# A change to a kernel

A Trainium2 kernel in raw Bass. Each change is traced through the code before it is run; then its result is given, and at the end why.

## The kernel

This version passes the check below. Parts that the changes do not touch are left out, as marked.

~~~python
import math
from contextlib import ExitStack
import concourse.bass as bass
from concourse import mybir
F32 = mybir.dt.float32
F32R = mybir.dt.float32r
U32 = mybir.dt.uint32
I32 = mybir.dt.int32
BF16 = mybir.dt.bfloat16
ALU = mybir.AluOpType
ACT = mybir.ActivationFunctionType
AX = mybir.AxisListType
P = 128
TOP_K = 4
EPS = 1e-5
HEAD_DIM = 64
def wait_alone(eng, sem, count):
    eng.wait_ge(sem, count)
    eng.nop(nofuse=True)
def flat(ap):
    names = " ".join("abcd"[:len(ap.shape) - 1])
    return ap.rearrange(f"p {names} -> p ({names})")
def spread(ap, axis, shape):
    return ap.unsqueeze(axis).to_broadcast(shape)
def wait(eng, sem, count):
    if isinstance(count, int) and count <= 0:
        return
    eng.wait_ge(sem, count)
def xattn_moe_kernel(nc, x, ctx, Wq1, Wk1, Wv1, Wq2, Wk2, Wv2, alpha_attn, Wout, bout,
                     gate_w, w1, w3, w2, out):
    B, S, D = x.shape
    INNER = Wq1.shape[1]
    E, _, I = w1.shape
    KT = D // P
    ST = S // P
    PAIRS = INNER // P
    STEPS = 2 * PAIRS
    PROJS = 6 * INNER * KT // 512
    LOWS = PROJS * 2 // 3
    SCALE = HEAD_DIM ** -0.5
    TOKENS = B * S
    TT = TOKENS // P
    GROUP = 2 * P
    REGION = TOKENS + GROUP
    ROW = D + 4
    GROUPS = TOKENS * TOP_K // GROUP + E
    MOST = TOKENS // GROUP
    DUMP = TOKENS * TOP_K
    PIECE = KT * INNER
    LOADS = 8
    TC = -(-GROUPS // P)
    assert S == 2 * P and D == 2 * P and INNER == 4 * P and I == P and B >= 4 and B % 4 == 0
    assert math.frexp(SCALE)[0] == 0.5
    assert GROUPS % LOADS == 0 and GROUPS >= 3 * LOADS
    ROUTER_STEPS = 20
    x_rows = nc.dram_tensor("x_rows", [E * REGION + E * GROUP, ROW], F32, kind="Internal").ap()
    y_rows = nc.dram_tensor("y_rows", [DUMP + 2 * E * GROUP, D], F32, kind="Internal").ap()
    mid_rows = nc.dram_tensor("mid_rows", [TOKENS, D], F32, kind="Internal").ap()
    group_table = nc.dram_tensor("group_table", [2, TC * P], I32, kind="Internal").ap()
    with ExitStack() as stack:
        def sb(name, shape, dt=F32, stack=stack):
            return stack.enter_context(nc.sbuf_tensor(name, shape, dt))
        def ps(name, shape, dt=F32, stack=stack):
            return stack.enter_context(nc.psum_tensor(name, shape, dt))
        def sem(name):
            return stack.enter_context(nc.semaphore(name))
        PROJ = [Wq2, Wk2, Wv2, Wk1, Wq1, Wv1]
        wgu_hi = sb("wgu_hi", [P, E, KT, 2, I], F32R)
        wdn_hi = sb("wdn_hi", [P, E, D], F32R)
# ... lines 70 to 72 left out
        ident = sb("ident", [P, P])
        before = sb("before", [P, P], BF16)
# ... lines 75 to 124 left out
            slotf = small("slotf", [P, ST, TOP_K])
            slot_i = small("slot_i", [P, ST, TOP_K], I32)
        with ExitStack() as later:
            late_slots = [sb(f"late_slot{i}", [P, PIECE], stack=later)[:, :] for i in range(E // 2 + E // 4)]
            wgu_lo = sb("wgu_lo", [P, E, KT, 2, I], F32R, later)
            wdn_lo = sb("wdn_lo", [P, E, D], F32R, later)
            wgu = [wgu_hi, wgu_lo]
            wdn = [wdn_hi, wdn_lo]
            xg = [sb(f"xg{i}", [P, 2, ROW], stack=later) for i in range(LOADS)]
            xgT = [[sb(f"xgT_hi{i}", [P, 2, KT, P], F32R, later), sb(f"xgT_lo{i}", [P, 2, KT, P], F32R, later)]
                   for i in range(2)]
            gated = [sb(f"gated{i}", [P, 2, I], stack=later) for i in range(2)]
            actT = [[sb(f"actT_hi{i}", [P, 2, P], F32R, later), sb(f"actT_lo{i}", [P, 2, P], F32R, later)]
                    for i in range(2)]
            y_out = [sb(f"y_out{i}", [P, 2, D], stack=later) for i in range(4)]
            plan = lambda name, shape, dt=F32: sb(name, shape, dt, later)
            count = plan("count", [P, E])
            over = plan("over", [P, E, MOST])
            ngroups = plan("ngroups", [P, E])
# ... lines 144 to 158 left out
            p_av = ps("p_av", [P, 2 * S], stack=a)
            p_x = ps("p_x", [P, 2 * S], stack=a)
        p_xt = ps("p_xt", [P, 2, 2, KT, P])
        p_gu = ps("p_gu", [P, 2, 2, 2 * I])
        p_at = ps("p_at", [P, 2, 512])
        p_y = ps("p_y", [P, 2, 2, D])
        sems = {}
        def new(*names):
            for n in names:
                sems[n] = sem(n)
            return [sems[n] for n in names] if len(names) > 1 else sems[names[0]]
        LATE_SLOTS = len(late_slots)
# ... lines 171 to 177 left out
        xg_in = [sem(f"xg_in{i}") for i in range(LOADS)]
        y_sent = [sem(f"y_sent{i}") for i in range(4)]
        y_back = [sem(f"y_back{i}") for i in range(4)]
        out_stored = [sem(f"out_stored{i}") for i in range(4)]
        consts_set, al_set, early_hi, early_lo, middle_hi, late_lo, gate_t, gate_hi, gate_lo = new(
            "consts_set", "al_set", "early_hi", "early_lo", "middle_hi", "late_lo", "gate_t", "gate_hi", "gate_lo")
# ... lines 184 to 196 left out
        xg_t, xgT_hi, xgT_lo, gu_done, tanh_done, gate_step, act_set, act_t, actT_hi, actT_lo, down_done, y_set = new(
            "xg_t", "xgT_hi_set", "xgT_lo_set", "gu_done", "tanh_done", "gate_step", "act_set", "act_t",
            "actT_hi_set", "actT_lo_set", "down_done", "y_set")
# ... lines 200 to 206 left out
        def gate_up_source(e, slot):
            v = slot.rearrange("p (e k g i) -> p e k g i", e=2, k=KT, g=2)
            return [(v[:, :, :, g, :], w[e:e + 2].rearrange("e (k p) i -> p e k i", p=P))
                    for g, w in enumerate((w1, w3))]
        def down_source(e, slot):
            return [(slot.rearrange("p (e n) -> p e n", e=4), w2[e:e + 4].rearrange("e p n -> p e n"))]
        EARLY = len(PROJ)
        QUERIES = (0, 4)
        LOAD_ORDER = (0, 1, 4, 3, 5, 2)
# ... lines 216 to 228 left out
        MIDDLE = len(middle)
# ... lines 230 to 236 left out
        LATE = len(late)
        def arrived(pieces, slots, n):
            return 16 * sum(len(pieces[m][1]) for m in range(n % slots, n + 1, slots))
        def norm1(b):
            return 1 if isinstance(b, int) and b == 0 else 2 * b
        def norm2(b, cur):
            return 2 * b + 1 if cur else 2 * b
        N_CONST = 3
        EARLY_BEFORE = {0: (0, 1, 2), 3: (3,), 2: (4,), 8: (5,)}
        MIDDLE_BEFORE = {0: {9: 0, 10: 1, 1: 2, 4: 3}, 1: {3: 8, 8: 9, 9: 10, 1: 11}}
        MIDDLE_STEPS = {3: 4, 4: 5, 5: 6, 6: 7}
        assert EARLY == 6 and MIDDLE == 12 and STEPS == 8
        ORDER = (0, 3, 2, 8, 6, 9, 10, 11, 1, 7, 4, 5)
        LOW_ORDER = tuple(n for n in ORDER if n not in (4, 5, 10, 11))
        def nth(n):
            return ORDER.index(n) + 1
        def nth_low(n):
            return LOW_ORDER.index(n) + 1
        def nth_scores(u):
            return (2, 1)[u] if u < 2 else u + 1
        def proj_bank(n):
            if n < 6:
                return p_s[:, (0, 2, 1, 3, 0, 1)[n], :]
            return (p_x[:, :], p_s[:, 3, :], p_s[:, 2, :], p_pt[:, 0, :], p_av[:, :], p_pt[:, 1, :])[n - 6]
        block = stack.enter_context(nc.Block())
        def stage_a(eng, body):
            body(-1, True, False, False, False)
            body(0, True, True, False, False)
            body(1, True, True, True, False)
            with eng.Fori(2, B - 1) as b:
                body(b, True, True, True, True)
            body(B - 1, False, True, True, True)
            body(B, False, False, True, True)
            body(B + 1, False, False, False, True)
        def stage_b(eng, body, before=0, after=3):
            for j in range(-before, LOADS):
                body(j, j % LOADS)
            with eng.Fori(1, GROUPS // LOADS - 1) as q:
                for r in range(LOADS):
                    body(LOADS * q + r, r)
            for j in range(GROUPS - LOADS, GROUPS + after):
                body(j, j % LOADS)
        def exists(j):
            return not isinstance(j, int) or 0 <= j < GROUPS
        def pad(eng, row, n, groups):
            to = x_rows[bass.ds(row, groups * GROUP), :].rearrange("(n p) d -> p n d", p=P)
            eng.dma_start(to[:, :, 0:D], spread(bias[:, :], 1, [P, 2 * groups, D])).then_inc(pads_sent, 16)
            eng.dma_start(to[:, :, D:D + 1].bitcast(I32), flat(pad_target[:, n:n + groups, :]).unsqueeze(2),
                          allow_slow_non_contiguous=True).then_inc(pads_sent, 16)
        def pad_experts(eng, experts):
            for e in experts:
                row = eng.value_load(base_i[0:1, e:e + 1], min_val=e * REGION, max_val=e * REGION + TOKENS)
                pad(eng, row, e, 1)
        @block.sync
        def _(sp):
# ... lines 292 to 295 left out
            def load_piece(pieces, n, arrivals):
                for dst, src in pieces[n][1]:
                    sp.dma_start(dst, src).then_inc(arrivals[n % len(arrivals)], 16)
            for n in range(EARLY):
                if n == 4:
# ... lines 301 to 307 left out
            def iteration(b, load, store):
                if load:
                    sp.wait_ge(x_t, b + 1)
                    sp.dma_start(rows[:, :, :], ctx_dram[b + 1]).then_inc(ctx_landed, 16)
                if store:
                    sp.wait_ge(mid_set, b)
                    sp.dma_start(mid_dram[b - 1], x_mid[:, :, :]).then_inc(mid_stored, 16)
                if load:
                    sp.wait_ge(ln1_set, b + 1)
                    sp.wait_ge(x_res_set, b + 1)
                    sp.dma_start(x_in[:, :, :], x_dram[b + 1]).then_inc(x_landed, 16)
# ... lines 319 to 341 left out
            def load_group(j, r):
                row = sp.value_load(table_row[0:1, 0, bass.ds(j, 1)], min_val=0, max_val=E * REGION + (E - 1) * GROUP)
                sp.dma_start(xg[r][:, :, 0:D + 1],
                             x_rows[bass.ds(row, GROUP), 0:D + 1].rearrange("(n p) d -> p n d", p=P)).then_inc(xg_in[r], 16)
            for r in range(LOADS):
                load_group(r, r)
            with sp.Fori(1, GROUPS // LOADS) as q:
                for r in range(LOADS):
                    wait_alone(sp, xg_t, LOADS * (q - 1) + r + 1)
                    sp.wait_ge(y_sent[r % 4], 32 * (2 * q + r // 4 - 1))
                    load_group(LOADS * q + r, r)
            for i in range(4):
                sp.wait_ge(y_sent[i], 32 * (GROUPS // 4))
            sp.wait_ge(mid_stored, 16 * B)
            for r in range(4):
# ... lines 357 to 365 left out
        def _(pool):
            for t in (ident, before, ones, routed):
                v = t[tuple([slice(None)] * len(t.shape))]
                pool.memset(v, 1.0 if t is ones or t is before else 0.0).then_inc(consts_set, 1)
            pool.wait_ge(consts_set, 4)
            pool.affine_select(out=ident[:, :], in_=ident[:, :], compare_op=ALU.not_equal, fill=1.0,
                               base=0, pattern=[[-1, P]], channel_multiplier=1).then_inc(consts_set, 1)
            pool.affine_select(out=before[:, :], in_=before[:, :], compare_op=ALU.is_gt, fill=0.0,
                               base=0, pattern=[[1, P]], channel_multiplier=-1).then_inc(consts_set, 1)
            pool.iota(pad_target[:, :, :], [[GROUP, 2 * E], [P, 2]], base=DUMP, channel_multiplier=1).then_inc(consts_set, 1)
            pool.memset(mhalf[:, :], -0.5).then_inc(consts_set, 1)
            for t, pattern, start, mult in (
                    (expert[:, :], [[1, E]], 0, 0),
# ... lines 379 to 384 left out
                pool.iota(t, pattern, base=start, channel_multiplier=mult,
                          allow_small_or_imprecise_dtypes=True).then_inc(consts_set, 1)
            pool.wait_ge(const_in, 16 * N_CONST)
            def rsqrt(n):
                pool.wait_ge(ve_set, n)
                pool.tensor_tensor(rstd[:, :], ve[:, :], mhalf[:, :], ALU.pow).then_inc(rstd_set, 1)
            def send(i):
                t, k = i // TOP_K, i % TOP_K
                pool.indirect_dma_start(x_rows, bass.IndirectOffsetOnAxis(ap=slot_i[:, t, k:k + 1], axis=0),
                                        routed[:, t, k, :], None).then_inc(rows_sent, 16)
            def normalise(b, u):
                pool.wait_ge(inv_set, STEPS * b + u + 1)
                pr, rc = probs[u % 2], inv[u % 2]
                for h, t in ((0, 0), (0, 1), (1, 0), (1, 1)):
                    g = 2 * h + t
                    pool.tensor_tensor(pr[:, h, t, :], pr[:, h, t, :], rc[:, g:g + 1].to_broadcast([P, S]),
                                       ALU.mult).then_inc(normed_p, 1)
            def iteration(b, nxt, cur, prev, old):
# ... lines 403 to 406 left out
                if old:
                    wait_alone(pool, router_step, ROUTER_STEPS * (b - 1))
                    wait_alone(pool, copies_set, b - 1)
                    for i in range(ST * TOP_K):
                        send(i)
# ... lines 412 to 415 left out
                if cur:
                    wait(pool, mid_set, b)
                    pool.wait_ge(x_landed, 16 * (b + 1))
                    pool.tensor_tensor(x_res[:, :, :], x_in[:, :, :], spread(bias[:, :], 1, [P, ST, D]),
                                       ALU.add).then_inc(x_res_set, 1)
                    for u in range(1, STEPS - 1):
                        normalise(b, u)
            stage_a(pool, iteration)
            def return_group(j, r):
                if exists(j):
                    wait_alone(pool, y_set, j + 1)
                    for i in range(2):
                        pool.indirect_dma_start(
                            y_rows, bass.IndirectOffsetOnAxis(ap=xg[r][:, i, D:D + 1].bitcast(I32), axis=0),
                            y_out[r % 4][:, i, :], None).then_inc(y_sent[r % 4], 16)
            stage_b(pool, return_group, after=0)
        @block.scalar
        def _(act):
            act.wait_ge(const_in, 16 * N_CONST)
            act.activation(al[:, 1:2], al[:, 0:1], ACT.Tanh, scale=0.5).then_inc(al_set, 1)
            act.wait_ge(gate_t, 1)
            act.copy(wgate[:, :, 0, :], p_x[:, 0:KT * E].rearrange("p (k e) -> p k e", k=KT)).then_inc(gate_hi, 1)
            act.wait_ge(al_set, 3)
            def early_piece(n):
                act.wait_ge(early_in[n % 4], arrived(early, 4, n))
                slot, _, hi, _, factor = early[n]
                act.activation(hi, slot, ACT.Copy, scale=factor).then_inc(early_hi, 1)
            def middle_piece(n):
                act.wait_ge(middle_in[n % 2], arrived(middle, 2, n))
                act.copy(middle[n][2], middle[n][0]).then_inc(middle_hi, 1)
            def value_evac(b, n, d):
                await_bank(b, n)
                act.activation(val[d][:, n % 2, :], proj_bank(n), ACT.Copy,
                               scale=alphas[:, d:d + 1]).then_inc(proj_out, 1)
            def proj_evac(b, n, dst):
                await_bank(b, n)
                act.copy(dst, proj_bank(n)).then_inc(proj_out, 1)
            def await_bank(b, n):
                if isinstance(b, int) and b == 0:
                    for m in EARLY_BEFORE.get(n, ()):
                        early_piece(m)
                if isinstance(b, int) and n in MIDDLE_BEFORE.get(b, ()):
                    middle_piece(MIDDLE_BEFORE[b][n])
                act.wait_ge(proj_done, PROJS * b + nth(n))
            def probsT_out(b, u):
                act.wait_ge(pt_done, 2 * (STEPS * b + u) + 1)
                wait(act, av_done, STEPS * b + u)
                act.copy(flat(probsT[:, 0, :, :]), p_pt[:, 0, :]).then_inc(pt_out_a, 1)
            def attn_evac(b, p):
                act.wait_ge(av_done, STEPS * b + 2 * p + 2)
                act.copy(attnT[:, p, :], p_av[:, 0:S]).then_inc(attn_out, 1)
            def exps(b, u):
                act.wait_ge(nmx_set, STEPS * b + u + 1)
                wait(act, pt_done, 2 * (STEPS * b + u - 1))
                wait(act, inv_set, STEPS * b + u - 1)
                for g in range(4):
                    h, t = g // 2, g % 2
                    act.activation(probs[u % 2][:, h, t, :], p_s[:, 2 * (u % 2) + h, t * S:(t + 1) * S], ACT.Exp,
                                   bias=nmx[u % 2][:, g:g + 1],
                                   accum_out=sums[u % 2][:, g:g + 1]).then_inc(exp_done, 1)
            def iteration(b, nxt, cur, prev, old):
# ... lines 477 to 482 left out
                if cur:
                    act.wait_ge(x_t, b + 1)
                    act.copy(flat(rowsT[1][0][:, :, :]), p_av[:, :]).then_inc(rowsT_hi, 1)
                    proj_evac(b, 3, flat(kT[1][0][:, 2:4, :]))
                    proj_evac(b, 2, flat(kT[1][0][:, 0:2, :]))
# ... lines 488 to 502 left out
                if prev:
                    act.wait_ge(moe_t, pb + 1)
                    wait(act, logits_done, pb)
                    act.copy(flat(moeT[0][:, :, :]), p_pt[:, 1, :]).then_inc(moeT_hi, 1)
                if cur:
                    value_evac(b, 4, 1)
# ... lines 509 to 532 left out
                if prev:
                    act.wait_ge(logits_read, pb + 1)
                    wait(act, router_step, ROUTER_STEPS * pb)
                    act.activation(pexp[:, :, :], lexp[:, :, :], ACT.Exp).then_inc(router_exp, 1)
                if cur:
                    probsT_out(b, 5)
                    exps(b, 7)
            def middle_step(b, u):
                if isinstance(b, int) and b == 0:
                    middle_piece(MIDDLE_STEPS[u])
            def context_hi(b):
                act.wait_ge(ctx_t, b + 1)
                act.copy(flat(rowsT[0][0][:, :, :]), p_x[:, :]).then_inc(rowsT_hi, 1)
            def copies(m, t):
                act.wait_ge(ln2_set, m + 1)
                ins = act.copy(routed[:, t, 1:TOP_K, 0:D], spread(routed[:, t, 0, 0:D], 1, [P, TOP_K - 1, D]))
                if t == ST - 1:
                    ins.then_inc(copies_set, 1)
            stage_a(act, iteration)
            act.wait_ge(plan_step, 15)
            pad_experts(act, range(1, E, 2))
            def group(j, r):
                if exists(j - 1):
                    i = (r + 1) % 2
                    act.wait_ge(gu_done, j)
                    wait(act, act_t, j - 2)
                    act.activation(gated[i][:, :, :], p_gu[:, i, :, 0:I], ACT.Tanh, scale=0.5).then_inc(tanh_done, 1)
                if exists(j - 2):
                    i = r % 2
                    act.wait_ge(act_t, j - 1)
                    wait(act, down_done, j - 3)
                    act.copy(flat(actT[i][0][:, :, :]), p_at[:, i, 0:2 * P]).then_inc(actT_hi, 1)
                if exists(j - 3):
                    i, o = (r + 1) % 2, (r + 1) % 4
                    act.wait_ge(down_done, j - 2)
                    wait(act, y_sent[o], 8 * (j - 3 - o))
                    act.copy(flat(y_out[o][:, :, :]), flat(p_y[:, i, :, :])).then_inc(y_set, 1)
                if exists(j + 1):
                    i = (r + 1) % 2
                    act.wait_ge(xg_t, j + 2)
                    wait(act, gu_done, j)
                    act.copy(flat(xgT[i][0][:, :, :, :]), flat(p_xt[:, i, :, :, :])).then_inc(xgT_hi, 1)
            stage_b(act, group, before=1, after=3)
            for r in range(4):
                act.wait_ge(z_step, ST * TOP_K * (r + 1))
                act.dma_start(out_dram[r], z[r][:, :, :]).then_inc(out_stored[r], 16)
# ... lines 579 to 586 left out
        def _(dve):
# ... lines 588 to 591 left out
            dve.tensor_tensor(wgate[:, :, 1, :], p_x[:, 0:KT * E].rearrange("p (k e) -> p k e", k=KT),
                              wgate[:, :, 0, :].bitcast(F32), ALU.subtract).then_inc(gate_lo, 1)
            dve.wait_ge(consts_set, 15)
            def probsT_out(b, u):
                dve.wait_ge(pt_done, 2 * (STEPS * b + u) + 2)
                wait(dve, av_done, STEPS * b + u)
                dve.tensor_copy(flat(probsT[:, 1, :, :]), p_pt[:, 1, :]).then_inc(pt_out_b, 1)
            def norm_stats(n, src):
                for t in range(ST):
                    last = dve.bn_stats(stats[:, t, :], src[:, t, :])
                last.then_inc(stats_set, 1)
                wait_alone(dve, stats_set, n)
                for t in range(ST):
                    last = dve.bn_aggr(mv[:, t, :], stats[:, t, :])
                last.then_inc(mv_set, 1)
                dve.wait_ge(mv_set, n)
                dve.tensor_scalar(ve[:, :], mv[:, :, 1], EPS, None, ALU.add).then_inc(ve_set, 1)
            def norm_apply(n, src, dst, done):
                dve.wait_ge(rstd_set, n)
                for t in range(ST):
                    last = dve.tensor_scalar(dst(t), src[:, t, :], mv[:, t, 0:1], rstd[:, t:t + 1],
                                             ALU.subtract, ALU.mult)
                last.then_inc(done, 1)
            def read_logits(m):
                step = ROUTER_STEPS * m
                parts = p_x[:, 0:2 * ST * E].rearrange("p (t a e) -> p t e a", t=ST, a=2)
                dve.wait_ge(logits_done, m + 1)
                dve.tensor_reduce(lsum[:, :, :], parts, AX.X, ALU.add).then_inc(router_step, 1)
                dve.wait_ge(router_step, step + 1)
                dve.tensor_reduce(lmax[:, :], lsum[:, :, :], AX.X, ALU.max).then_inc(router_step, 1)
                dve.wait_ge(router_step, step + 2)
                dve.tensor_tensor(lexp[:, :, :], lsum[:, :, :], spread(lmax[:, :], 2, [P, ST, E]),
                                  ALU.subtract).then_inc(logits_read, 1)
            def router_top(m):
                step = ROUTER_STEPS * m
                wait_alone(dve, router_exp, m + 1)
                for t in range(ST):
                    dve.max(top[:, t, :], pexp[:, t, :]).then_inc(router_step, 1)
                dve.wait_ge(router_step, step + 4)
                dve.tensor_reduce(tsum[:, :], top[:, :, 0:TOP_K], AX.X, ALU.add).then_inc(router_step, 1)
                for t in range(ST):
                    dve.max_index(topi[:, t, :], top[:, t, :], pexp[:, t, :]).then_inc(router_step, 1)
            def router_onehot(m):
                step = ROUTER_STEPS * m
                TE = [P, ST, TOP_K, E]
                dve.wait_ge(router_step, step + 7)
                dve.tensor_copy(topf[:, :, :], topi[:, :, 0:TOP_K]).then_inc(router_step, 1)
                dve.reciprocal(trec[:, :], tsum[:, :]).then_inc(router_step, 1)
                dve.wait_ge(router_step, step + 9)
                dve.tensor_tensor(onehot[:, :, :, :], spread(spread(expert[:, :], 1, [P, TOP_K, E]), 1, TE),
                                  spread(topf[:, :, :], 3, TE), ALU.is_equal).then_inc(router_step, 1)
                dve.scalar_tensor_tensor(share[:, bass.ds(ST * m, ST), :], top[:, :, 0:TOP_K], 0.5,
                                         spread(trec[:, :], 2, [P, ST, TOP_K]),
                                         ALU.mult, ALU.mult).then_inc(router_step, 1)
            def router_chosen(m):
                step = ROUTER_STEPS * m
                dve.wait_ge(router_step, step + 11)
                dve.tensor_reduce(chosen[:, :, :], onehot[:, :, :, :].rearrange("p t k e -> p t e k"), AX.X,
                                  ALU.add).then_inc(router_step, 1)
                dve.wait_ge(router_step, step + 12)
                dve.tensor_copy(chosen_b[:, :, :], chosen[:, :, :]).then_inc(router_step, 1)
            def route(m):
                step = ROUTER_STEPS * m
                TE = [P, ST, TOP_K, E]
# ... lines 656 to 670 left out
            def row_max(b, u):
                dve.wait_ge(scores_done, STEPS * b + nth_scores(u))
                i = u % 2
                wait(dve, exp_done, 4 * (STEPS * b + u - 1))
                dve.tensor_reduce(nmx[i][:, :], p_s[:, 2 * i:2 * i + 2, :].rearrange("p h (t k) -> p (h t) k", t=ST),
                                  AX.X, ALU.max, negate=True).then_inc(nmx_set, 1)
            def normalise(b, u):
                i = u % 2
                dve.wait_ge(exp_done, 4 * (STEPS * b + u + 1))
                wait(dve, normed_p, 4 * (STEPS * b + u - 1))
                dve.reciprocal(inv[i][:, :], sums[i][:, :]).then_inc(inv_set, 1)
            def context_lo(b):
                dve.wait_ge(rowsT_hi, 2 * b + 1)
                dve.tensor_tensor(flat(rowsT[0][1][:, :, :]), p_x[:, :],
                                  flat(rowsT[0][0][:, :, :]).bitcast(F32), ALU.subtract).then_inc(rowsT_lo, 1)
            def proj_rest(b, n, dst):
                if isinstance(b, int) and b == 0:
                    for m in EARLY_BEFORE.get(n, ()):
                        dve.wait_ge(early_hi, m + 1)
                        slot, _, hi, lo, factor = early[m]
                        dve.scalar_tensor_tensor(lo, slot, factor, hi.bitcast(F32),
                                                 ALU.mult, ALU.subtract).then_inc(early_lo, 1)
                dve.wait_ge(proj_out, PROJS * b + nth(n))
                dve.tensor_tensor(flat(dst[1]), proj_bank(n), flat(dst[0]).bitcast(F32), ALU.subtract).then_inc(proj_lo, 1)
            def half(parts, i):
                return [t[:, 2 * i:2 * i + 2, :] for t in parts]
            def iteration(b, nxt, cur, prev, old):
# ... lines 698 to 728 left out
                if prev:
                    dve.wait_ge(outp_done, pb + 1)
                    dve.wait_ge(x_res_set, pb + 1)
                    wait(dve, mid_stored, 16 * pb)
                    dve.tensor_tensor(flat(x_mid[:, :, :]), p_x[:, :], flat(x_res[:, :, :]),
                                      ALU.add).then_inc(mid_set, 1)
# ... lines 735 to 741 left out
                if prev:
                    wait(dve, rows_sent, 16 * ST * TOP_K * pb)
                    norm_apply(norm2(b, cur), x_mid, lambda t: routed[:, t, 0, 0:D], ln2_set)
                if cur:
                    proj_rest(b, 1, half(qT[0], 1))
                    proj_rest(b, 7, half(kT[0], 1))
                if prev:
                    dve.wait_ge(moeT_hi, pb + 1)
                    dve.tensor_tensor(flat(moeT[1][:, :, :]), p_pt[:, 1, :],
                                      flat(moeT[0][:, :, :]).bitcast(F32), ALU.subtract).then_inc(moeT_lo, 1)
                if nxt:
                    dve.wait_ge(x_landed, 16 * (b + 2))
# ... lines 754 to 773 left out
            def planned(ins):
                n_steps[0] += 1
                ins.then_inc(plan_step, 1)
                dve.wait_ge(plan_step, n_steps[0])
            TE = [P, TC, E]
# ... lines 779 to 796 left out
            for n in range(LATE):
                dve.wait_ge(late_in[n], arrived(late, LATE_SLOTS, n))
                slot, _, hi, lo = late[n]
                dve.tensor_tensor(lo, slot, hi.bitcast(F32), ALU.subtract).then_inc(late_lo, 1)
            def group(j, r):
                if exists(j - 1):
                    i = (r + 1) % 2
                    dve.wait_ge(tanh_done, j)
                    dve.scalar_tensor_tensor(gated[i][:, :, :], gated[i][:, :, :], 1.0, p_gu[:, i, :, 0:I],
                                             ALU.add, ALU.mult).then_inc(gate_step, 1)
                    dve.wait_ge(gate_step, j)
                    dve.tensor_tensor(gated[i][:, :, :], p_gu[:, i, :, I:2 * I], gated[i][:, :, :],
                                      ALU.mult).then_inc(act_set, 1)
                if exists(j - 2):
                    i = r % 2
                    dve.wait_ge(actT_hi, j - 1)
                    wait(dve, down_done, j - 3)
                    dve.tensor_tensor(flat(actT[i][1][:, :, :]), p_at[:, i, 0:2 * P],
                                      flat(actT[i][0][:, :, :]).bitcast(F32), ALU.subtract).then_inc(actT_lo, 1)
                if exists(j + 1):
                    i = (r + 1) % 2
                    dve.wait_ge(xgT_hi, j + 2)
                    wait(dve, gu_done, j)
                    dve.tensor_tensor(flat(xgT[i][1][:, :, :, :]), flat(p_xt[:, i, :, :, :]),
                                      flat(xgT[i][0][:, :, :, :]).bitcast(F32), ALU.subtract).then_inc(xgT_lo, 1)
            stage_b(dve, group, before=1, after=2)
            def total(b, r, loads):
                dve.wait_ge(y_back[r], loads)
                for k in range(TOP_K):
                    for t in range(ST):
                        if k:
                            dve.wait_ge(z_step, ST * TOP_K * b + ST * k + t - 1)
                        dve.scalar_tensor_tensor(z[r][:, t, :], y_in[r][:, t, k, :],
                                                 share[:, bass.ds(ST * b + t, 1), k], z[r][:, t, :],
                                                 ALU.mult, ALU.add).then_inc(z_step, 1)
# ... lines 832 to 838 left out
        def _(pe):
# ... lines 840 to 844 left out
            PASSES = ((0, 0), (0, 1), (1, 0))
            def transpose_rows(dst, src):
                for k in range(KT):
                    for t in range(ST):
                        mm = pe.transpose(dst[:, k * S + t * P:k * S + (t + 1) * P],
                                          src(t)[:, k * P:(k + 1) * P], ident[:, :])
                return mm
            def project_cols(n, w, pair0):
                for j in range(2):
                    c = (pair0 + j) * P
                    i = 0
                    for k in range(KT):
                        for a, r in PASSES:
                            mm = pe.matmul(proj_bank(n)[:, j * S:(j + 1) * S], wp[a][:, w, k, c:c + P],
                                           rowsT[w // 3][r][:, k, :], start=(i == 0), stop=(i == 5))
                            i += 1
                mm.then_inc(proj_done, 1)
            def project_rows(n, w, t):
                i = 0
                for k in range(KT):
                    for r, a in PASSES:
                        mm = pe.matmul(proj_bank(n), rowsT[w // 3][r][:, k, t * P:(t + 1) * P], wp[a][:, w, k, :],
                                       start=(i == 0), stop=(i == 5))
                        i += 1
                mm.then_inc(proj_done, 1)
            def project(b, n):
                if n == 0:
# ... lines 872 to 874 left out
                if n == 0:
                    wait(pe, exp_done, 4 * (STEPS * b - 1))
                elif n == 3:
                    wait(pe, exp_done, 4 * STEPS * b)
                elif n == 6:
                    if not isinstance(b, int) or b >= 2:
                        pe.wait_ge(router_step, ROUTER_STEPS * (b - 2) + 15)
                elif n == 9:
                    wait(pe, pt_out_a, STEPS * b)
                elif n == 10:
                    wait(pe, attn_out, PAIRS * b)
                elif n == 11:
                    wait(pe, pt_out_b, STEPS * b)
                elif n == 1:
                    pe.wait_ge(exp_done, 4 * (STEPS * b + 2))
# ... lines 890 to 950 left out
            def context_t(b):
                pe.wait_ge(ctx_landed, 16 * (b + 1))
                if isinstance(b, int) and b == 0:
                    pe.wait_ge(gate_lo, 1)
                elif isinstance(b, int) and b == 1:
                    pe.wait_ge(proj_lo, nth_low(6))
                else:
                    pe.wait_ge(mid_set, b - 1)
                transpose_rows(p_x, lambda t: rows[:, t, :]).then_inc(ctx_t, 1)
            def rows_t(b):
                pe.wait_ge(ln1_set, b + 1)
                wait(pe, attn_out, PAIRS * b - 1)
                transpose_rows(p_av, lambda t: rows[:, t, :]).then_inc(x_t, 1)
            def moe_rows_t(m, cur):
                pe.wait_ge(ln2_set, m + 1)
                pe.wait_ge(pt_out_b, STEPS * (m + 1) + (1 if cur else 0))
                transpose_rows(p_pt[:, 1, :], lambda t: routed[:, t, 0, 0:D]).then_inc(moe_t, 1)
# ... lines 968 to 980 left out
            def logits(m, nxt):
                pe.wait_ge(moeT_lo, m + 1)
                if nxt:
                    pe.wait_ge(rowsT_lo, 2 * m + 5)
                for t in range(ST):
                    c = 2 * E * t
                    for k in range(KT):
                        pe.matmul(p_x[:, c:c + 2 * E], moeT[0][:, k, t * P:(t + 1) * P],
                                  flat(wgate[:, k, :, :]), start=(k == 0), stop=False, skip_group_check=True)
                        mm = pe.matmul(p_x[:, c:c + E], moeT[1][:, k, t * P:(t + 1) * P],
                                       wgate[:, k, 0, :], start=False, stop=(k == KT - 1), skip_group_check=True)
                mm.then_inc(logits_done, 1)
            def places(m):
                pe.wait_ge(router_step, ROUTER_STEPS * m + 13)
                pe.matmul(p_x[:, 64:64 + E], before[:, :], chosen_b[:, 0, :], start=True, stop=True)
                pe.matmul(p_x[:, 64 + E:64 + 2 * E], before[:, :], chosen_b[:, 1, :], start=True, stop=False)
                pe.matmul(p_x[:, 64 + E:64 + 2 * E], ones[:, :], chosen_b[:, 0, :], start=False, stop=True)
                pe.matmul(p_x[:, 96:96 + E], ones[:, :], chosen_b[:, 0, :], start=True, stop=False)
                pe.matmul(p_x[:, 96:96 + E], ones[:, :], chosen_b[:, 1, :], start=False,
                          stop=True).then_inc(places_done, 1)
# ... lines 1001 to 1063 left out
            pe.wait_ge(middle_hi, MIDDLE)
            pe.wait_ge(late_lo, LATE)
            def expert_of(j):
                return pe.value_load(table_row[0:1, 1, bass.ds(j, 1)], min_val=0, max_val=E - 1)
            experts = {}
            def group(j, r):
                if exists(j - 2) and r < 2:
                    experts[(r - 2) % LOADS] = expert_of(j - 2)
                if exists(j + 1):
                    i = (r + 1) % 2
                    pe.wait_ge(xg_in[(r + 1) % LOADS], xg_loads(j + 1, r + 1))
                    wait(pe, xgT_lo, j)
                    for n in range(2):
                        for k in range(KT):
                            mm = pe.transpose(p_xt[:, i, n, k, :], xg[(r + 1) % LOADS][:, n, k * P:(k + 1) * P], ident[:, :])
                    mm.then_inc(xg_t, 1)
                if exists(j):
                    i = r % 2
                    experts[r] = expert_of(j)
                    pe.wait_ge(xgT_lo, j + 1)
                    wait(pe, act_set, j - 1)
                    for n in range(2):
                        m = 0
                        for k in range(KT):
                            for h, a in PASSES:
                                mm = pe.matmul(p_gu[:, i, n, :], xgT[i][h][:, n, k, :],
                                               wgu[a][:, bass.ds(experts[r], 1), k, :, :].rearrange("p e g i -> p (e g i)"),
                                               start=(m == 0), stop=(m == 5))
                                m += 1
                    mm.then_inc(gu_done, 1)
                if exists(j - 1):
                    i = (r + 1) % 2
                    pe.wait_ge(act_set, j)
                    wait(pe, actT_lo, j - 2)
                    for n in range(2):
                        mm = pe.transpose(p_at[:, i, n * P:(n + 1) * P], gated[i][:, n, :], ident[:, :])
                    mm.then_inc(act_t, 1)
                if exists(j - 2):
                    i = r % 2
                    pe.wait_ge(actT_lo, j - 1)
                    wait(pe, y_set, j - 3)
                    for n in range(2):
                        for m, (h, a) in enumerate(PASSES):
                            mm = pe.matmul(p_y[:, i, n, :], actT[i][h][:, n, :],
                                           wdn[a][:, bass.ds(experts[(r - 2) % LOADS], 1), :].rearrange("p e d -> p (e d)"),
                                           start=(m == 0), stop=(m == 2))
                    mm.then_inc(down_done, 1)
            def xg_loads(j, r):
                return 16 // LOADS * (j - r % LOADS) + 16
            stage_b(pe, group, before=1, after=2)
_INS = ['x', 'ctx_1024', 'L0_xattn_Wq1', 'L0_xattn_Wk1', 'L0_xattn_Wv1', 'L0_xattn_Wq2', 'L0_xattn_Wk2',
        'L0_xattn_Wv2', 'L0_xattn_alpha_attn', 'L0_xattn_Wout', 'L0_xattn_bout', 'L0_ffn_gate_w', 'L0_ffn_w1',
        'L0_ffn_w3', 'L0_ffn_w2']
def kernel(**inputs):
# ... lines 1118 to 1123 left out
    for name in _INS:
        a = _np.ascontiguousarray(inputs[name])
        arrays[f"in_{name}_dram"] = a
        args.append(nc.dram_tensor(f"in_{name}_dram", a.shape, _mybir.dt.from_np(a.dtype), kind="ExternalInput").ap())
    shape = _np.shape(inputs["x"])
    args.append(nc.dram_tensor("out_0_dram", shape, _mybir.dt.float32, kind="ExternalOutput").ap())
# ... lines 1130 to 1133 left out
~~~

## The check

Each version is built for the chip and then run in the instruction-level simulator with its race detector on. The run must end, and the outputs must be finite and agree with the reference within bounds. A version can fail by a data race, a semaphore race, a deadlock, NaN or inf, wrong values, a read of memory that it has not written, or a refusal by the build. The simulator fills memory that was never written with NaN and refuses most reads of bytes that still belong to an earlier tile.

## Change 1, to the kernel above

~~~diff
--- before.py
+++ after.py
@@ -47,7 +47,7 @@
     MOST = TOKENS // GROUP
     DUMP = TOKENS * TOP_K
     PIECE = KT * INNER
-    LOADS = 8
+    LOADS = 16
     TC = -(-GROUPS // P)
     assert S == 2 * P and D == 2 * P and INNER == 4 * P and I == P and B >= 4 and B % 4 == 0
     assert math.frexp(SCALE)[0] == 0.5
@@ -125,18 +125,22 @@
             slotf = small("slotf", [P, ST, TOP_K])
             slot_i = small("slot_i", [P, ST, TOP_K], I32)
         with ExitStack() as later:
-            late_slots = [sb(f"late_slot{i}", [P, PIECE], stack=later)[:, :] for i in range(E // 2 + E // 4)]
-            wgu_lo = sb("wgu_lo", [P, E, KT, 2, I], F32R, later)
-            wdn_lo = sb("wdn_lo", [P, E, D], F32R, later)
-            wgu = [wgu_hi, wgu_lo]
-            wdn = [wdn_hi, wdn_lo]
-            xg = [sb(f"xg{i}", [P, 2, ROW], stack=later) for i in range(LOADS)]
+            with ExitStack() as loading:
+                late_slots = [sb(f"late_slot{i}", [P, PIECE], stack=loading)[:, :] for i in range(E // 2 + E // 4)]
+            xg_more = [sb(f"xg{i}", [P, 2, ROW], stack=later) for i in range(LOADS // 2, LOADS)]
             xgT = [[sb(f"xgT_hi{i}", [P, 2, KT, P], F32R, later), sb(f"xgT_lo{i}", [P, 2, KT, P], F32R, later)]
                    for i in range(2)]
             gated = [sb(f"gated{i}", [P, 2, I], stack=later) for i in range(2)]
             actT = [[sb(f"actT_hi{i}", [P, 2, P], F32R, later), sb(f"actT_lo{i}", [P, 2, P], F32R, later)]
                     for i in range(2)]
             y_out = [sb(f"y_out{i}", [P, 2, D], stack=later) for i in range(4)]
+            spare = sb("spare", [P, PIECE * len(late_slots) - LOADS * ROW - 2 * (4 * KT * P + 2 * I + 4 * P) - 8 * D],
+                       stack=later)
+            wgu_lo = sb("wgu_lo", [P, E, KT, 2, I], F32R, later)
+            wdn_lo = sb("wdn_lo", [P, E, D], F32R, later)
+            wgu = [wgu_hi, wgu_lo]
+            wdn = [wdn_hi, wdn_lo]
+            xg = [sb(f"xg{i}", [P, 2, ROW], stack=later) for i in range(LOADS // 2)] + xg_more
             plan = lambda name, shape, dt=F32: sb(name, shape, dt, later)
             count = plan("count", [P, E])
             over = plan("over", [P, E, MOST])
@@ -344,11 +348,13 @@
                 sp.dma_start(xg[r][:, :, 0:D + 1],
                              x_rows[bass.ds(row, GROUP), 0:D + 1].rearrange("(n p) d -> p n d", p=P)).then_inc(xg_in[r], 16)
             for r in range(LOADS):
+                if r == LOADS // 2:
+                    sp.wait_ge(late_lo, LATE)
                 load_group(r, r)
             with sp.Fori(1, GROUPS // LOADS) as q:
                 for r in range(LOADS):
                     wait_alone(sp, xg_t, LOADS * (q - 1) + r + 1)
-                    sp.wait_ge(y_sent[r % 4], 32 * (2 * q + r // 4 - 1))
+                    sp.wait_ge(y_sent[r % 4], 32 * (LOADS // 4 * (q - 1) + r // 4 + 1))
                     load_group(LOADS * q + r, r)
             for i in range(4):
                 sp.wait_ge(y_sent[i], 32 * (GROUPS // 4))
@@ -552,27 +558,27 @@
             act.wait_ge(plan_step, 15)
             pad_experts(act, range(1, E, 2))
             def group(j, r):
+                if exists(j + 1):
+                    i = (r + 1) % 2
+                    act.wait_ge(xg_t, j + 2)
+                    wait(act, gu_done, j)
+                    act.copy(flat(xgT[i][0][:, :, :, :]), flat(p_xt[:, i, :, :, :])).then_inc(xgT_hi, 1)
                 if exists(j - 1):
                     i = (r + 1) % 2
                     act.wait_ge(gu_done, j)
                     wait(act, act_t, j - 2)
                     act.activation(gated[i][:, :, :], p_gu[:, i, :, 0:I], ACT.Tanh, scale=0.5).then_inc(tanh_done, 1)
-                if exists(j - 2):
-                    i = r % 2
-                    act.wait_ge(act_t, j - 1)
-                    wait(act, down_done, j - 3)
+                if exists(j - 3):
+                    i = (r + 1) % 2
+                    act.wait_ge(act_t, j - 2)
+                    wait(act, down_done, j - 4)
                     act.copy(flat(actT[i][0][:, :, :]), p_at[:, i, 0:2 * P]).then_inc(actT_hi, 1)
-                if exists(j - 3):
-                    i, o = (r + 1) % 2, (r + 1) % 4
-                    act.wait_ge(down_done, j - 2)
-                    wait(act, y_sent[o], 8 * (j - 3 - o))
+                if exists(j - 5):
+                    i, o = (r + 1) % 2, (r - 5) % 4
+                    act.wait_ge(down_done, j - 4)
+                    wait(act, y_sent[o], 8 * (j - 5 - o))
                     act.copy(flat(y_out[o][:, :, :]), flat(p_y[:, i, :, :])).then_inc(y_set, 1)
-                if exists(j + 1):
-                    i = (r + 1) % 2
-                    act.wait_ge(xg_t, j + 2)
-                    wait(act, gu_done, j)
-                    act.copy(flat(xgT[i][0][:, :, :, :]), flat(p_xt[:, i, :, :, :])).then_inc(xgT_hi, 1)
-            stage_b(act, group, before=1, after=3)
+            stage_b(act, group, before=1, after=5)
             for r in range(4):
                 act.wait_ge(z_step, ST * TOP_K * (r + 1))
                 act.dma_start(out_dram[r], z[r][:, :, :]).then_inc(out_stored[r], 16)
@@ -799,27 +805,23 @@
                 slot, _, hi, lo = late[n]
                 dve.tensor_tensor(lo, slot, hi.bitcast(F32), ALU.subtract).then_inc(late_lo, 1)
             def group(j, r):
+                i = (r + 1) % 2
+                if exists(j + 1):
+                    dve.wait_ge(xgT_hi, j + 2)
+                    dve.tensor_tensor(flat(xgT[i][1][:, :, :, :]), flat(p_xt[:, i, :, :, :]),
+                                      flat(xgT[i][0][:, :, :, :]).bitcast(F32), ALU.subtract).then_inc(xgT_lo, 1)
                 if exists(j - 1):
-                    i = (r + 1) % 2
                     dve.wait_ge(tanh_done, j)
                     dve.scalar_tensor_tensor(gated[i][:, :, :], gated[i][:, :, :], 1.0, p_gu[:, i, :, 0:I],
                                              ALU.add, ALU.mult).then_inc(gate_step, 1)
                     dve.wait_ge(gate_step, j)
                     dve.tensor_tensor(gated[i][:, :, :], p_gu[:, i, :, I:2 * I], gated[i][:, :, :],
                                       ALU.mult).then_inc(act_set, 1)
-                if exists(j - 2):
-                    i = r % 2
-                    dve.wait_ge(actT_hi, j - 1)
-                    wait(dve, down_done, j - 3)
+                if exists(j - 3):
+                    dve.wait_ge(actT_hi, j - 2)
                     dve.tensor_tensor(flat(actT[i][1][:, :, :]), p_at[:, i, 0:2 * P],
                                       flat(actT[i][0][:, :, :]).bitcast(F32), ALU.subtract).then_inc(actT_lo, 1)
-                if exists(j + 1):
-                    i = (r + 1) % 2
-                    dve.wait_ge(xgT_hi, j + 2)
-                    wait(dve, gu_done, j)
-                    dve.tensor_tensor(flat(xgT[i][1][:, :, :, :]), flat(p_xt[:, i, :, :, :]),
-                                      flat(xgT[i][0][:, :, :, :]).bitcast(F32), ALU.subtract).then_inc(xgT_lo, 1)
-            stage_b(dve, group, before=1, after=2)
+            stage_b(dve, group, before=1, after=3)
             def total(b, r, loads):
                 dve.wait_ge(y_back[r], loads)
                 for k in range(TOP_K):
@@ -1067,18 +1069,17 @@
                 return pe.value_load(table_row[0:1, 1, bass.ds(j, 1)], min_val=0, max_val=E - 1)
             experts = {}
             def group(j, r):
-                if exists(j - 2) and r < 2:
-                    experts[(r - 2) % LOADS] = expert_of(j - 2)
-                if exists(j + 1):
-                    i = (r + 1) % 2
-                    pe.wait_ge(xg_in[(r + 1) % LOADS], xg_loads(j + 1, r + 1))
-                    wait(pe, xgT_lo, j)
+                i = r % 2
+                if exists(j - 4) and r < 4:
+                    experts[(r - 4) % LOADS] = expert_of(j - 4)
+                if exists(j + 2):
+                    pe.wait_ge(xg_in[(r + 2) % LOADS], xg_loads(j + 2, r + 2))
+                    wait(pe, xgT_lo, j + 1)
                     for n in range(2):
                         for k in range(KT):
-                            mm = pe.transpose(p_xt[:, i, n, k, :], xg[(r + 1) % LOADS][:, n, k * P:(k + 1) * P], ident[:, :])
+                            mm = pe.transpose(p_xt[:, i, n, k, :], xg[(r + 2) % LOADS][:, n, k * P:(k + 1) * P], ident[:, :])
                     mm.then_inc(xg_t, 1)
                 if exists(j):
-                    i = r % 2
                     experts[r] = expert_of(j)
                     pe.wait_ge(xgT_lo, j + 1)
                     wait(pe, act_set, j - 1)
@@ -1091,26 +1092,24 @@
                                                start=(m == 0), stop=(m == 5))
                                 m += 1
                     mm.then_inc(gu_done, 1)
-                if exists(j - 1):
-                    i = (r + 1) % 2
-                    pe.wait_ge(act_set, j)
-                    wait(pe, actT_lo, j - 2)
+                if exists(j - 2):
+                    pe.wait_ge(act_set, j - 1)
+                    wait(pe, actT_lo, j - 3)
                     for n in range(2):
                         mm = pe.transpose(p_at[:, i, n * P:(n + 1) * P], gated[i][:, n, :], ident[:, :])
                     mm.then_inc(act_t, 1)
-                if exists(j - 2):
-                    i = r % 2
-                    pe.wait_ge(actT_lo, j - 1)
-                    wait(pe, y_set, j - 3)
+                if exists(j - 4):
+                    pe.wait_ge(actT_lo, j - 3)
+                    wait(pe, y_set, j - 5)
                     for n in range(2):
                         for m, (h, a) in enumerate(PASSES):
                             mm = pe.matmul(p_y[:, i, n, :], actT[i][h][:, n, :],
-                                           wdn[a][:, bass.ds(experts[(r - 2) % LOADS], 1), :].rearrange("p e d -> p (e d)"),
+                                           wdn[a][:, bass.ds(experts[(r - 4) % LOADS], 1), :].rearrange("p e d -> p (e d)"),
                                            start=(m == 0), stop=(m == 2))
                     mm.then_inc(down_done, 1)
             def xg_loads(j, r):
                 return 16 // LOADS * (j - r % LOADS) + 16
-            stage_b(pe, group, before=1, after=2)
+            stage_b(pe, group, before=2, after=4)
 _INS = ['x', 'ctx_1024', 'L0_xattn_Wq1', 'L0_xattn_Wk1', 'L0_xattn_Wv1', 'L0_xattn_Wq2', 'L0_xattn_Wk2',
         'L0_xattn_Wv2', 'L0_xattn_alpha_attn', 'L0_xattn_Wout', 'L0_xattn_bout', 'L0_ffn_gate_w', 'L0_ffn_w1',
         'L0_ffn_w3', 'L0_ffn_w2']
~~~

### Trace

1. The hunks, in order.
 - `LOADS` goes from 8 to 16.
 - `late_slots` move to an inner stack `loading`, closed at once. `xg_more` (xg8 to xg15), `xgT`, `gated`, `actT`, `y_out` and `spare` take those bytes, then come `wgu_lo`, `wdn_lo`, xg0 to xg7 and the plan tensors.
 - SP waits `late_lo >= LATE` before slot 8, and its `y_sent` count changes.
 - ACT: the xgT copy moves first, actT lags by 3, y_out by 5, `after=5`.
 - DVE: the xgT remainder moves first, actT lags by 3, three waits go, `after=3`.
 - PE: transposes lead by 2, p_at lags by 2, p_y lags by 4, `before=2, after=4`.

2. Shapes. GROUPS = 4B + E. `MIDDLE == 12`, together with pieces that cover two experts (gate/up) and four experts (down), gives E/2 + E/4 = 12, so E = 16. B is a multiple of 4, so GROUPS is a multiple of 16. `GROUPS >= 3 * LOADS` becomes 48 and needs B >= 8. B is not printed, so B = 8 or more cannot be confirmed; the traces below use 48.

3. Does `spare` get a positive size and put `wgu_lo` where it was? In floats per partition: late slots 12 × 1024 = 12288; xg_more 8 × 520 = 4160 (LOADS*ROW = 16 × 260 = 4160); xgT 4 × 512 = 2048; gated 512; actT 1024; y_out 2048. The sum is 9792, so spare is 2496. `wgu_lo` starts at 12288 as before, and xg0 to xg7 follow `wdn_lo` as before. The extra slots fit inside the late region, and the end of the `later` stack falls by 5632 floats.

4. Can anything overwrite a late slot before its last reader?
 - The printed reader is DVE, `dve.tensor_tensor(lo, slot, hi.bitcast(F32), ALU.subtract).then_inc(late_lo, 1)`. It waits `late_in` first.
 - xg8 and up are written by SP after `late_lo >= LATE`.
 - PE waits `pe.wait_ge(late_lo, LATE)` before its first transpose, and ACT writes xgT only after `xg_t`, so xgT is ordered. gated, actT and y_out come later in the same chain.
 - DVE's own xgT write waits `xgT_hi`, hence the same chain.
 Every new tenant of these bytes has an edge back to the last slot read.

5. Does SP's new wait deadlock? DVE's late loop precedes its groups and needs only late loads. Their issue is in lines left out, but nothing printed makes it depend on slot 8. Slots 0 to 7 keep their addresses and their earlier ordering.

6. The plan tensors move down by 5632 floats, onto bytes that xgT through y_out used to overlay. Phase-A buffers lie there, and `count` and `over` are written earlier than xgT was. Could a DMA from `routed` or `slot_i` still be reading? The layout and the start of the plan are in lines left out, so this stays open.

7. xg slot reuse. Slot r of trip q replaces group 16(q-1)+r, whose return uses sem r%4 and is occurrence 4(q-1)+r//4+1. The wait is 32 × that. For q=1, r=5 it is 32 × 2, which is groups 1 and 5. The transposes of that group are covered by `xg_t >= 16(q-1)+r+1`. `xg_loads` is (j - r%16) + 16: j+2=0, r+2=16 gives 16; j+2=16 gives 32; j+2=18, r+2=2 gives 32. All agree with one DMA per slot per trip.

8. PE banks. p_xt, p_gu, p_at and p_y each hold 512 floats per index i, so one bank per index.
 - T(j+2) overwrites group j: `xgT_lo >= j+1`, the last reader being DVE, which follows ACT.
 - GU(j) overwrites j-2: `act_set >= j-1`.
 - AT(j-2) overwrites j-4: `actT_lo >= j-3`.
 - Y(j-4) overwrites j-6: `y_set >= j-5`.
 No bank is written before both engines left it; the Trainium skill (PSUM) requires that separation per bank and quadrant.

9. ACT writes.
 - xgT(j+1) replaces j-1: `gu_done >= j`.
 - gated(j-1) replaces j-3: `act_t >= j-2`.
 - actT(j-3) replaces j-5: `down_done >= j-4`.
 - y_out(j-5) replaces j-9: `y_sent[o] >= 8(j-5-o)`. At j=16, m=11, o=3 and the count is 64: groups 3 and 7 returned.
 All indices have the parity of their group.

10. DVE lost `gu_done` and `down_done`. Is xgT_lo(j+1) free of GU(j-1)? DVE waits `xgT_hi >= j+2`, which ACT increments after its own `gu_done >= j`. Likewise `actT_hi >= j-2` follows ACT's `down_done >= j-4`. Those removals are covered transitively.

11. Startup by hand. PE j=-2 and j=-1 transpose groups 0 and 1. ACT j=-1 makes xgT(0), and DVE sets `xgT_lo` to 1. PE j=0: T(2) needs 1, GU(0) needs 1. ACT j=0 copies group 1 with `xg_t` 2. PE j=1: T(3) needs `xgT_lo` 2, then GU(1). ACT j=1: xgT(2) needs `xg_t` 3 and `gu_done` 1, then tanh(0). PE j=2: T(4) needs `xgT_lo` 3, GU(2) and AT(0) need `act_set` 1. ACT j=3: actT(0) with `act_t` 1. PE j=4: Y(0) needs `actT_lo` 1. ACT j=5: y(0) with `down_done` 1. PE j=6: Y(2) needs `y_set` 1. Every wait is met by an earlier step, so no cycle appears.

12. Middle and tail. In Fori, j = 16..31, so j+2 and j-5 exist. `experts` for j-4 with r<4 are reloaded into keys 12 to 15 before use; r>=4 uses the same trip's value. Tail: PE to j=51 gives Y(47); ACT to 52 gives y(47); DVE to 50 gives actT(47). Increments total 48 each, and Pool waits `y_set` up to 48. `experts` has sixteen keys in place of eight; the code states no limit.

13. Semaphore sharing. Two returns share `y_sent[o]`, but group g+4's cannot start before g's 32 have arrived, since y_out waits for them. Each wait asks for a full total, so partial counts of two groups cannot meet it.

14. The riskiest new access is the DMA into xg8 to xg15 over the late slots, closed by `sp.wait_ge(late_lo, LATE)`. The open points are the moved plan tensors and the group-count assertion. The printed pipeline is consistent, so a pass is expected.

Verdict before the run: it passes the check (chance of passing: 70 in 100).

### Result

The version passed the check. It also gave the right result on a Trainium2 chip.

## Why change 1 passed

A near version failed with a data race:

~~~text
PsumBankConflict: PSUM bank conflict (core 0): Activation READ(p_at) and the earlier PE WRITE(p_at) both use PSUM bank 5, partitions 0-31, and nothing orders them: the earlier instruction is PE instruction #11118 and engine Activation is only synchronized with PE instructions through #11100.
Prior Instruction I-7048 :  PE Matmult out=[dt.float32@p_at_set+384:[[512, 128], [1, 128]]] in=[dt.float32@ident_set:[[128, 128], [1, 128]], dt.float32@gated1_set+128:[[256, 128], [1, 128]]] start_tensor_calc=True stop_tensor_calc=True is_transpose=True tile_size=(128, 128) tile_position=(0, 0)  update:S[act_t]++1
[cut]
~~~

From that version to this one (the hunks that bear on the fault; 8 others are left out):

~~~diff
--- before.py
+++ after.py
@@ -163,6 +164,6 @@
             p_x = ps("p_x", [P, 2 * S], stack=a)
         p_xt = ps("p_xt", [P, 2, 2, KT, P])
-        p_gu = ps("p_gu", [P, 3, 2, 2 * I])
-        p_at = ps("p_at", [P, 2, 2 * P])
+        p_gu = ps("p_gu", [P, 2, 2, 2 * I])
+        p_at = ps("p_at", [P, 2, 512])
         p_y = ps("p_y", [P, 2, 2, D])
         sems = {}
@@ -556,25 +559,25 @@
             pad_experts(act, range(1, E, 2))
             def group(j, r):
+                if exists(j + 1):
+                    i = (r + 1) % 2
+                    act.wait_ge(xg_t, j + 2)
+                    wait(act, gu_done, j)
+                    act.copy(flat(xgT[i][0][:, :, :, :]), flat(p_xt[:, i, :, :, :])).then_inc(xgT_hi, 1)
                 if exists(j - 1):
-                    i = (r - 1) % 3
+                    i = (r + 1) % 2
                     act.wait_ge(gu_done, j)
-                    wait(act, act_t, j - 3)
+                    wait(act, act_t, j - 2)
                     act.activation(gated[i][:, :, :], p_gu[:, i, :, 0:I], ACT.Tanh, scale=0.5).then_inc(tanh_done, 1)
                 if exists(j - 3):
-                    i, h = r % 3, (r + 1) % 2
+                    i = (r + 1) % 2
                     act.wait_ge(act_t, j - 2)
-                    wait(act, down_done, j - 5)
-                    act.copy(flat(actT[i][0][:, :, :]), p_at[:, h, :]).then_inc(actT_hi, 1)
+                    wait(act, down_done, j - 4)
+                    act.copy(flat(actT[i][0][:, :, :]), p_at[:, i, 0:2 * P]).then_inc(actT_hi, 1)
                 if exists(j - 5):
-                    h, o = (r + 1) % 2, (r - 5) % 4
+                    i, o = (r + 1) % 2, (r - 5) % 4
                     act.wait_ge(down_done, j - 4)
                     wait(act, y_sent[o], 8 * (j - 5 - o))
-                    act.copy(flat(y_out[o][:, :, :]), flat(p_y[:, h, :, :])).then_inc(y_set, 1)
-                if exists(j + 2):
-                    i, h = (r + 2) % 3, r % 2
-                    act.wait_ge(xg_t, j + 3)
-                    wait(act, gu_done, j)
-                    act.copy(flat(xgT[i][0][:, :, :, :]), flat(p_xt[:, h, :, :, :])).then_inc(xgT_hi, 1)
-            stage_b(act, group, UNROLL, before=2, after=5)
+                    act.copy(flat(y_out[o][:, :, :]), flat(p_y[:, i, :, :])).then_inc(y_set, 1)
+            stage_b(act, group, before=1, after=5)
             for r in range(4):
                 act.wait_ge(z_step, ST * TOP_K * (r + 1))
@@ -812,14 +819,8 @@
                                       ALU.mult).then_inc(act_set, 1)
                 if exists(j - 3):
-                    i, h = r % 3, (r + 1) % 2
                     dve.wait_ge(actT_hi, j - 2)
-                    dve.tensor_tensor(flat(actT[i][1][:, :, :]), p_at[:, h, :],
+                    dve.tensor_tensor(flat(actT[i][1][:, :, :]), p_at[:, i, 0:2 * P],
                                       flat(actT[i][0][:, :, :]).bitcast(F32), ALU.subtract).then_inc(actT_lo, 1)
-                if exists(j + 2):
-                    i, h = (r + 2) % 3, r % 2
-                    dve.wait_ge(xgT_hi, j + 3)
-                    dve.tensor_tensor(flat(xgT[i][1][:, :, :, :]), flat(p_xt[:, h, :, :, :]),
-                                      flat(xgT[i][0][:, :, :, :]).bitcast(F32), ALU.subtract).then_inc(xgT_lo, 1)
-            stage_b(dve, group, UNROLL, before=2, after=3)
+            stage_b(dve, group, before=1, after=3)
             def total(b, r, loads):
                 dve.wait_ge(y_back[r], loads)
@@ -1089,22 +1089,20 @@
                             for h, a in PASSES:
                                 mm = pe.matmul(p_gu[:, i, n, :], xgT[i][h][:, n, k, :],
-                                               wgu[a][:, bass.ds(experts[r % LOADS], 1), k, :, :].rearrange("p e g i -> p (e g i)"),
+                                               wgu[a][:, bass.ds(experts[r], 1), k, :, :].rearrange("p e g i -> p (e g i)"),
                                                start=(m == 0), stop=(m == 5))
                                 m += 1
                     mm.then_inc(gu_done, 1)
                 if exists(j - 2):
-                    i, h = (r - 2) % 3, r % 2
                     pe.wait_ge(act_set, j - 1)
                     wait(pe, actT_lo, j - 3)
                     for n in range(2):
-                        mm = pe.transpose(p_at[:, h, n * P:(n + 1) * P], gated[i][:, n, :], ident[:, :])
+                        mm = pe.transpose(p_at[:, i, n * P:(n + 1) * P], gated[i][:, n, :], ident[:, :])
                     mm.then_inc(act_t, 1)
                 if exists(j - 4):
-                    i, h = (r - 4) % 3, r % 2
                     pe.wait_ge(actT_lo, j - 3)
                     wait(pe, y_set, j - 5)
                     for n in range(2):
-                        for m, (v, a) in enumerate(PASSES):
-                            mm = pe.matmul(p_y[:, h, n, :], actT[i][v][:, n, :],
+                        for m, (h, a) in enumerate(PASSES):
+                            mm = pe.matmul(p_y[:, i, n, :], actT[i][h][:, n, :],
                                            wdn[a][:, bass.ds(experts[(r - 4) % LOADS], 1), :].rearrange("p e d -> p (e d)"),
                                            start=(m == 0), stop=(m == 2))
~~~

The easiest break is `p_at`. PE issues the transpose of group g under `wait(pe, actT_lo, j - 3)` with g = j-2. That proves only that group g-2 has left `p_at`, so ACT may still be copying g-1 while PE writes g.

`p_at = ps("p_at", [P, 2, 512])` makes this safe. Each index is 512 FP32 values, one 2 KiB bank, so consecutive groups use different banks. Reuse of the same bank, g after g-2, is covered by the wait, because DVE increments `actT_lo` after its read and ACT's copy precedes it through `actT_hi`.

The near version kept that wait but declared `p_at` as `[P, 2, 2 * P]`: both halves, 2 × 256 = 512 floats, fill one bank. Its message names a PE write at `p_at_set+384` (half 1, second transpose) against an ACT read of `p_at` in bank 5, likely half 0 of the neighbouring group. Disjoint columns do not help: by the PSUM page of the Trainium skill, two engines on one bank and quadrant at once collide whatever the addresses, so with this wait kept each half needs its own bank.

Here the four tensors come to two banks each, eight in all. The near version spent the spare bank on a third `p_gu` index. The full-bank declaration already stood in the kernel before the change. The near version was not run on a chip.

The trace in hindsight. The forecast was right. Step 8 decided it: one bank per index, and "AT(j-2) overwrites j-4: `actT_lo >= j-3`". Step 10 closed the removed DVE waits correctly.

One false count, in step 1: "three waits go". DVE loses two waits outright, `wait(dve, down_done, j - 3)` and `wait(dve, gu_done, j)`; its `actT_hi` wait is only renumbered. The verdict does not rest on it.

Step 2 took E = 16 from lines partly left out, and step 6 left open whether a DMA could still be reading phase-A buffers under the moved plan tensors. The pass settles the group-count assertion and shows no fault from the moved plan tensors in the simulator; the chip result was right as well.

To carry over. When a pipeline lets PE write one index of a PSUM tensor while another engine reads the next index, check that each index fills its own 2 KiB bank, and that the wait covers reuse of the same bank.
